# A change to a kernel

A Trainium2 kernel in raw Bass for eight cores. Each change is traced through the code before it is run; then its result is given, and at the end why.

## The inputs

The reference program's inputs, by name, type and shape, before any split over the cores:

~~~text
x: float32 [64, 64, 64, 32]
L0_conv_w1r: float32 [32, 32, 16, 16, 16]
L0_conv_w1i: float32 [32, 32, 16, 16, 16]
L0_conv_w2r: float32 [32, 32, 16, 16, 16]
L0_conv_w2i: float32 [32, 32, 16, 16, 16]
L0_conv_w3r: float32 [32, 32, 16, 16, 16]
L0_conv_w3i: float32 [32, 32, 16, 16, 16]
L0_conv_w4r: float32 [32, 32, 16, 16, 16]
L0_conv_w4i: float32 [32, 32, 16, 16, 16]
L1_conv_grid: float32 [12]
L1_conv_W: float32 [32, 8]
L2_conv_W: float32 [4, 3, 3, 32, 32]
L2_conv_b: float32 [4, 32]
L3_conv_W: float32 [32, 32, 32, 32]
~~~

## The kernel

This version passes the check below. Parts that the changes do not touch are left out, as marked.

~~~python
from contextlib import ExitStack
import concourse.bass as bass
from concourse import mybir
F32 = mybir.dt.float32
BF16 = mybir.dt.bfloat16
ALU = mybir.AluOpType
ACT = mybir.ActivationFunctionType
AX_X = mybir.AxisListType.X
D = H = W = 64
C = 32
G = 16
PAIR = 2
NP = D // PAIR
# ... lines 14 to 23 left out
KNOTS, BASES, ORDER = 12, 8, 3
# ... lines 25 to 39 left out
    def sem(self, name):
        return self.ctx.enter_context(self.nc.semaphore(f"{self.tag}_{name}"))
# ... lines 42 to 60 left out
        self.s_ms = pl.sem("s_ms")
        self.s_own = pl.sem("s_own")
        self.s_pm = pl.sem("s_pm")
        self.s_dev = pl.sem("s_dev")
        self.s_dev2 = pl.sem("s_dev2")
        self.s_sq = pl.sem("s_sq")
        self.s_pv = pl.sem("s_pv")
        self.s_vr = pl.sem("s_vr")
        self.s_ve = pl.sem("s_ve")
        self.s_rstd = pl.sem("s_rstd")
        self.s_mh = pl.sem("s_mh")
def row_stats_start(dve, st, i, x):
    for g in range(G):
        ins = dve.bn_stats(st.bn[:, g, :], x[:, g * 128:g * 128 + 128])
    ins.then_inc(st.s_bn, 1)
    dve.wait_ge(st.s_bn, i + 1)
    dve.tensor_tensor(st.ms[:, :], st.bn[:, :, 1], st.bn[:, :, 4], ALU.add).then_inc(st.s_ms, 1)
    dve.wait_ge(st.s_ms, i + 1)
    dve.tensor_tensor(st.own[:, :, :], st.ms[:].unsqueeze(2).broadcast_to([128, G, PAIR]),
                      st.var[:, :, 0].unsqueeze(1).broadcast_to([128, G, PAIR]), ALU.mult).then_inc(st.s_own, 1)
def row_stats_middle(dve, st, i):
    dve.wait_ge(st.s_pm, i + 1)
    dve.tensor_tensor(st.dev[:, :, :], st.bn[:, :, 1::3], st.pm.unsqueeze(2).broadcast_to([128, G, 2]),
                      ALU.subtract).then_inc(st.s_dev, 1)
    dve.wait_ge(st.s_dev, i + 1)
    dve.scalar_tensor_tensor(st.dev2[:, :, :], st.dev[:, :, :], float(W), st.dev[:, :, :],
                             ALU.mult, ALU.mult).then_inc(st.s_dev2, 1)
    dve.wait_ge(st.s_dev2, i + 1)
    dve.tensor_tensor(st.sq[:, :, :], st.dev2[:, :, :], st.bn[:, :, 2::3], ALU.add).then_inc(st.s_sq, 1)
def row_stats_end(dve, st, i, p):
    dve.wait_ge(st.s_pv, i + 1)
    dve.tensor_reduce(st.vr[:, :, :], st.pv.rearrange("p (d g c) -> p d g c", d=PAIR, c=2), AX_X,
                      ALU.add).then_inc(st.s_vr, 1)
    if later(i):
        dve.wait_ge(st.s_rstd, i - 1)
    dve.wait_ge(st.s_vr, i + 1)
    dve.tensor_scalar(st.ve[p][:, :, :], st.vr[:, :, :], EPS, None, ALU.add).then_inc(st.s_ve, 1)
    dve.wait_ge(st.s_ve, i + 1)
    dve.transpose(st.turned[p][:], st.ve[p][:].rearrange("q d g -> q (d g)")).then_inc(st.s_turn, 1)
def row_mean_tensor(pe, st, i):
    pe.wait_ge(st.s_ms, i + 1)
    pe.matmul(st.pm, st.avg[:, :], st.ms[:, :], start=True, stop=True).then_inc(st.s_pm, 1)
def row_variance_tensor(pe, st, i):
    pe.wait_ge(st.s_sq, i + 1)
    for d2 in range(PAIR):
        ins = pe.matmul(st.pv[:, d2 * 32:d2 * 32 + 32], st.var[:, d2, :],
                        st.sq[:, :, :].rearrange("p g c -> p (g c)"), start=True, stop=True)
    ins.then_inc(st.s_pv, 1)
def row_stats_root(pool, st, i, p):
    pool.wait_ge(st.s_turn, i + 1)
    pool.tensor_tensor(st.root[p][:], st.turned[p][:, 0:1], st.mhalf[:, 0, 0:1], ALU.pow).then_inc(st.s_rstd, 1)
class ForwardStats:
    def __init__(self, pl):
        self.bn = [pl.sb(f"bn{p}", [128, G, 6]) for p in range(2)]
        self.sums = pl.sb("sums", [128, 2, G])
        self.avg_in = pl.sem("avg_in")
        self.minus_mean = [pl.sb(f"minus_mean{p}", [128, G]) for p in range(2)]
        self.dev = pl.sb("dev", [128, G, 2])
        self.dev2 = pl.sb("dev2", [128, G, 2])
        self.sq2 = pl.sb("sq2", [128, G, 2])
        self.ve = pl.sb("ve", [128, 2, G])
        self.turned = [pl.sb(f"turned{p}", [128, PAIR * G]) for p in range(2)]
        self.root = [pl.sb(f"root{p}", [128, PAIR]) for p in range(4)]
        self.rstd = pl.sb("rstd", [128, PAIR, 2 * G])
        self.mhalf = pl.sb("mhalf", [128, PAIR])
        self.avg = pl.sb("avg", [128, 128])
        self.pmv = pl.ps("pmv")[:, 0:2 * G]
        self.s_bn, self.s_ms, self.s_pmv = pl.sem("s_bn"), pl.sem("s_ms"), pl.sem("s_pmv")
        self.s_mean, self.s_dev, self.s_dev2 = pl.sem("s_mean"), pl.sem("s_dev"), pl.sem("s_dev2")
        self.s_sq2, self.s_sq = pl.sem("s_sq2"), pl.sem("s_sq")
        self.s_ve, self.s_turn, self.s_root = pl.sem("s_ve"), pl.sem("s_turn"), pl.sem("s_root")
        self.s_rstd, self.s_mh = pl.sem("s_rstd"), pl.sem("s_mh")
class Layer0:
    QUARTER = NP // 4
    RING, EARLY = 5, 4
    FIRST = RING + 2
    PIECES = 4
    ZBUFS, MOVED = 4, 8
    def __init__(self, nc, ctx, once, weights):
        pl = Places(nc, ctx, "L0")
# ... lines 141 to 146 stand in the diff
        self.w_in = [pl.sem(f"w_in{p}") for p in range(self.FIRST)]
        self.fd, self.ed = pl.sb("fd", [128, 128]), pl.sb("ed", [128, 2, 128])
        self.diag = pl.sb("diag", [128, 8])
        self.tables_in = pl.sem("tables_in")
        self.z_out = [pl.sem(f"z_out{p}") for p in range(self.ZBUFS)]
        self.read = 0
    def read_back(self, eng, spectra_dram, lo, hi, cut=0, cuts=1):
        for p in range(self.ZBUFS):
            eng.wait_ge(self.z_out[p], 64 * ((hi + self.ZBUFS - 1 - p) // self.ZBUFS))
        quarter, width = lo // self.QUARTER, KW * 1024 // cuts
        rows = PAIR * (hi - lo)
        at, many = 0, 2 * rows
        eng.dma_start(self.modes[4 * at + quarter:4 * (at + many - 1) + quarter + 1:4, cut * width:(cut + 1) * width],
                      spectra_dram[quarter].rearrange("r d k s f -> (r d) (k s f)")
                      [at:at + many, cut * width:(cut + 1) * width]).then_inc(self.modes_in, 16)
        self.read += 1
    def row_of(self, image, ri):
        quarter, at = divmod(image, D // 4)
        return 4 * (ri * D // 4 + at) + quarter
    def all_in(self, eng):
        eng.wait_ge(self.modes_in, 16 * self.read)
# ... lines 168 to 175 stand in the diff
        turn, slot = divmod(half - self.FIRST, self.RING)
        return slot, (half - self.FIRST if turn == 0 else half - self.RING), turn + 2
    def weights_of(self, half):
        slot = self.place(half)[0]
        return self.once[slot - self.RING] if slot >= self.RING else self.w_buf[slot]
    def load_weights(self, eng, half):
        eng.dma_start(self.weights_of(half)[:, :], self.weights[half]).then_inc(self.w_in[self.place(half)[0]], 16)
    def load_piece(self, eng, half, piece):
        eng.dma_start(self.weights_of(half)[piece::self.PIECES], self.weights[half][piece::self.PIECES]
                      ).then_inc(self.w_in[self.place(half)[0]], 16)
    def loaded(self, half):
        slot, _, times = self.place(half)
        return self.w_in[slot], 16 * (self.PIECES + times - 1)
def phase_forward(nc, x, consts, spectra_dram, l0):
    with ExitStack() as ctx:
        pl = Places(nc, ctx, "A")
        BUFS = 5
        last, (once, turned) = l0.w_buf[l0.EARLY], l0.once
        X = [once[:, 0:ROW], once[:, ROW:2 * ROW], last[:, 0:ROW], last[:, ROW:2 * ROW], pl.sb("x4", [128, ROW])[:]]
        XN = [turned[:, p * ROW:(p + 1) * ROW] for p in range(2)]
        rows = [pl.sb(f"rows{p}", [128, G, 2, PAIR * KHP]) for p in range(2)]
        ZBUFS = l0.ZBUFS
        Z = [pl.sb(f"z{p}", [128, PAIR, KHP, 2, G // 2]) for p in range(ZBUFS)]
        fh = pl.sb("fh", [128, 2 * PAIR * KHP])
        fw = pl.sb("fw", [128, 2, 128])
        P_h = [pl.ps(f"ph{b}") for b in range(3)]
        P_z = [[pl.ps(f"pz{p}{half}") for half in range(2)] for p in range(2)]
        st = ForwardStats(pl)
        s_const = pl.sem("const")
        x_in = [pl.sem(f"x_in{p}") for p in range(BUFS)]
        z_out = l0.z_out
        s_xn = {"act": pl.sem("xn_act"), "pool": pl.sem("xn_pool")}
        s_h, s_rows, s_w, s_z = pl.sem("h"), pl.sem("rows"), pl.sem("w"), pl.sem("z")
        xv = x.rearrange("(n d) h w c -> n h d (w c)", d=PAIR)
        block = ctx.enter_context(nc.Block())
        STEPS = NP + 3
        BANKS = [(0, 6), (6, 11), (11, 16)]
        ON_ACT = 8
        PIECE_AT = {2 + 7 * i // 4: divmod(i, l0.PIECES) for i in range(l0.EARLY * l0.PIECES)}
        READ_AT = {hi + 4 + cut: (hi - l0.QUARTER, hi, cut) for hi in (8, 16, 24) for cut in range(4)}
        def store(eng, n, signs):
            p, (quarter, at) = n % ZBUFS, divmod(n, l0.QUARTER)
            eng.wait_ge(s_z, 2 * (n + 1))
            for sign in signs:
                for ri in range(2):
                    lo = sign * 64 + ri * 32
                    dst = spectra_dram[quarter, ri, at * PAIR:(at + 1) * PAIR, :, sign]
# ... lines 223 to 229 stand in the diff
                for d2 in range(PAIR):
                    row = l0.row_of(n * PAIR + d2, ri)
# ... lines 232 to 238 stand in the diff
                sp.dma_start(X[s % BUFS], xv[s]).then_inc(x_in[s % BUFS], 16)
            load(0)
            sp.dma_start(st.avg[:], consts["avg"]).then_inc(st.avg_in, 16)
            load(1)
            for dst, name in ((fh, "fh0"), (fw, "fw0")):
                sp.dma_start(dst[:], consts[name]).then_inc(s_const, 16)
            load(2)
            for s in range(STEPS):
                if s + 3 < NP:
                    if s + 3 >= BUFS:
                        for e in s_xn.values():
                            sp.wait_ge(e, s + 3 - BUFS + 1)
                    load(s + 3)
                if s == 4:
                    for dst, name in ((l0.fd, "fd0"), (l0.ed, "ed0"), (l0.diag, "diag8")):
                        sp.dma_start(dst[:], consts[name]).then_inc(l0.tables_in, 16)
                if NP - 2 <= s <= NP:
                    for e in s_xn.values():
                        sp.wait_ge(e, NP - 3)
                    for piece in ((0,), (1,), (2, 3))[s - NP + 2]:
                        l0.load_piece(sp, l0.EARLY, piece)
# ... lines 260 to 270 stand in the diff
                sp.wait_ge(e, NP)
            for piece in range(l0.PIECES):
                l0.load_piece(sp, l0.RING, piece)
            l0.moved_in(sp, NP - 2)
        @block.scalar
        def _(act):
            def keep_rows(n, b):
                lo, hi = BANKS[b]
                act.wait_ge(s_h, len(BANKS) * n + b + 1)
                if b == 0 and n >= 2:
                    act.wait_ge(s_w, n - 1)
                act.activation(rows[n % 2][:, lo:hi].rearrange("p g r n -> p (g r n)"),
                               P_h[b][:, 0:(hi - lo) * 2 * PAIR * KHP], ACT.Copy).then_inc(s_rows, 1)
            for s in range(NP + 1):
                if s >= 1:
                    keep_rows(s - 1, 0)
                if s < NP:
                    act.wait_ge(st.s_mean, s + 1)
                    if s >= 2:
                        act.wait_ge(s_h, len(BANKS) * (s - 1))
                    for g in range(ON_ACT):
                        ins = act.activation(XN[s % 2][:, g * 128:g * 128 + 128].rearrange("p (c w) -> p c w", c=2),
                                             X[s % BUFS].rearrange("p (w g c) -> p g c w", g=G, c=2)[:, g],
                                             ACT.Identity, bias=st.minus_mean[s % 2][:, g:g + 1])
                    ins.then_inc(s_xn["act"], 1)
# ... lines 296 to 303 stand in the diff
                pool.wait_ge(st.s_turn, n + 1)
                if n >= 4:
                    pool.wait_ge(st.s_rstd, PAIR * (n - 3))
                pool.tensor_tensor(st.root[n % 4][:], st.turned[n % 2][:, 0:PAIR], st.mhalf[:], ALU.pow).then_inc(st.s_root, 1)
            pool.memset(st.mhalf[:], -0.5).then_inc(st.s_mh, 1)
            pool.wait_ge(st.s_mh, 1)
            for n in range(NP):
                pool.wait_ge(st.s_mean, n + 1)
                if n >= 2:
                    pool.wait_ge(s_h, len(BANKS) * (n - 1))
                pool.tensor_tensor(XN[n % 2][:, ON_ACT * 128:].rearrange("p (g c w) -> p g c w", c=2, w=W),
                                   X[n % BUFS].rearrange("p (w g c) -> p g c w", g=G, c=2)[:, ON_ACT:],
                                   st.minus_mean[n % 2][:, ON_ACT:].unsqueeze(2).unsqueeze(3)
                                   .broadcast_to([128, G - ON_ACT, 2, W]), ALU.add).then_inc(s_xn["pool"], 1)
# ... lines 318 to 323 stand in the diff
                p = m % ZBUFS
                dve.wait_ge(st.s_root, m + 1)
                if m >= 1:
                    dve.wait_ge(s_z, 2 * m)
                for d2 in range(PAIR):
                    dve.transpose(st.rstd[:, d2], st.root[m % 4][:, d2:d2 + 1].broadcast_to([128, 2 * G])
                                  ).then_inc(st.s_rstd, 1)
                dve.wait_ge(st.s_rstd, PAIR * (m + 1))
                dve.wait_ge(s_w, m + 1)
                stored = len([n for n in range(min(m, NP - l0.MOVED)) if n % ZBUFS == p])
                if stored:
                    dve.wait_ge(z_out[p], 64 * stored)
                moved = len([n for n in range(NP - l0.MOVED, m) if n % ZBUFS == p])
                if moved:
                    dve.wait_ge(l0.moved[p], 16 * 8 * moved)
                for half in range(2):
                    dve.tensor_tensor(Z[p][:, :, :, half].rearrange("p d h g -> p g d h"),
                                      P_z[m % 2][half][:, 0:8 * PAIR * KHP].rearrange("p (g d h) -> p g d h", g=8, d=PAIR),
                                      st.rstd[:, :, half * 8:half * 8 + 8].rearrange("p d g -> p g d").unsqueeze(3)
                                      .broadcast_to([128, 8, PAIR, KHP]), ALU.mult).then_inc(s_z, 1)
            for s in range(STEPS):
                k, m = s - 1, s - 3
                if s < NP:
                    dve.wait_ge(x_in[s % BUFS], 16 * (s // BUFS + 1))
                    xg = X[s % BUFS].rearrange("p (w g c) -> p g w c", g=G, c=2)
                    for g in range(G):
                        ins = dve.bn_stats(st.bn[s % 2][:, g, :], xg[:, g])
                    ins.then_inc(st.s_bn, 1)
                    dve.wait_ge(st.s_bn, s + 1)
                    dve.tensor_tensor(st.sums[:, 0], st.bn[s % 2][:, :, 1], st.bn[s % 2][:, :, 4], ALU.add).then_inc(st.s_ms, 1)
                if m >= 0:
                    spectra(m)
                if s <= NP:
                    dve.wait_ge(st.s_pmv, s + 1)
                if s < NP:
                    dve.tensor_tensor(st.dev[:, :, :], st.bn[s % 2][:, :, 1::3], st.pmv[:, 0:G].unsqueeze(2).broadcast_to([128, G, 2]),
                                      ALU.subtract).then_inc(st.s_dev, 1)
                if 0 <= k < NP:
                    if k >= 1:
                        dve.wait_ge(st.s_turn, k)
                    dve.tensor_scalar(st.ve[:], st.pmv[:, G:2 * G].unsqueeze(1).broadcast_to([128, 2, G]), 1.0 / W, EPS,
                                      ALU.mult, ALU.add).then_inc(st.s_ve, 1)
                if s < NP:
                    dve.wait_ge(st.s_dev, s + 1)
                    dve.scalar_tensor_tensor(st.dev2[:, :, :], st.dev[:, :, :], float(W), st.dev[:, :, :],
                                             ALU.mult, ALU.mult).then_inc(st.s_dev2, 1)
                if 0 <= k < NP:
                    dve.wait_ge(st.s_ve, k + 1)
                    if k >= 2:
                        dve.wait_ge(st.s_root, k - 1)
                    dve.transpose(st.turned[k % 2][:], st.ve[:].rearrange("p a g -> p (a g)")).then_inc(st.s_turn, 1)
                if s < NP:
                    dve.wait_ge(st.s_dev2, s + 1)
                    dve.tensor_tensor(st.sq2[:, :, :], st.dev2[:, :, :], st.bn[s % 2][:, :, 2::3], ALU.add).then_inc(st.s_sq2, 1)
                    if s >= 2:
                        for e in s_xn.values():
                            dve.wait_ge(e, s - 1)
                    dve.tensor_scalar(st.minus_mean[s % 2][:, :], st.pmv[:, 0:G], -1.0, None, ALU.mult).then_inc(st.s_mean, 1)
                    dve.wait_ge(st.s_sq2, s + 1)
                    dve.tensor_tensor(st.sums[:, 1], st.sq2[:, :, 0], st.sq2[:, :, 1], ALU.add).then_inc(st.s_sq, 1)
        @block.tensor
        def _(pe):
            pe.wait_ge(st.avg_in, 16)
            def averages(s):
                lo, hi = (0 if s < NP else G), (2 * G if s >= 1 else G)
                if s < NP:
                    pe.wait_ge(st.s_ms, s + 1)
                if s >= 1:
                    pe.wait_ge(st.s_sq, s)
                    pe.wait_ge(st.s_mean, s)
                    pe.wait_ge(st.s_dev, s)
                if s >= 2:
                    pe.wait_ge(st.s_ve, s - 1)
                pe.matmul(st.pmv[:, lo:hi], st.avg[:, :], st.sums[:].rearrange("p a g -> p (a g)")[:, lo:hi],
                          start=True, stop=True).then_inc(st.s_pmv, 1)
            def over_h(n, b):
                if b == 0:
                    pe.wait_ge(s_xn["act"], n + 1)
                    pe.wait_ge(s_xn["pool"], n + 1)
                if n >= 1:
                    pe.wait_ge(s_rows, len(BANKS) * (n - 1) + b + 1)
                lo, hi = BANKS[b]
                width = 2 * PAIR * KHP
                for g in range(lo, hi):
                    ins = pe.matmul(P_h[b][:, (g - lo) * width:(g - lo + 1) * width], XN[n % 2][:, g * 128:g * 128 + 128],
# ... lines 409 to 419 left out
            for s in range(NP + 2):
                if s <= NP:
# ... lines 422 to 424 left out
                if 1 <= s <= NP:
# ... lines 426 to 428 left out
                if 1 <= s <= NP:
# ... lines 430 to 433 left out
        pl = Places(nc, ctx, "B")
# ... lines 435 to 593 left out
class LayerConstants:
    KG = KNOTS // 4
    def __init__(self, nc, ctx, while_made, consts, params):
        pl, tmp = Places(nc, ctx, "K", side="right"), Places(nc, while_made, "M", side="right")
# ... lines 598 to 682 left out
    def conv_bias(self, dve):
        self.own_channel(dve, self.bias)
        pairs = self.BT[:].rearrange("q (g e) -> q g e", e=2)
        self.link(dve, dve.tensor_reduce(self.both[:], pairs, AX_X, ALU.add))
        self.link(dve, dve.scalar_tensor_tensor(pairs, self.both[:].unsqueeze(2).broadcast_to([128, G, 2]), -0.5, pairs,
                                                ALU.mult, ALU.add))
        self.own_channel(dve, self.apart)
    def knot_products(self, dve):
# ... lines 691 to 693 left out
        def gap(a, b):
            lo = KNOTS * a + b
            return flat[:, lo:lo + (KNOTS + 1) * (BASES - 1) + 1:KNOTS + 1]
# ... lines 697 to 732 left out
def phase_images(nc, x, keep, conv3_w, images_dram, spectra3_dram, mixed_dram, out):
    with ExitStack() as ctx:
        pl = Places(nc, ctx, "C")
# ... lines 736 to 865 left out
        def copies(eng, i, lo, hi, at, cols, sem):
            for k, w4 in [divmod(n, 4) for n in range(lo, hi)]:
# ... lines 868 to 873 left out
        def store_z(eng, i, p, channels):
# ... lines 875 to 877 left out
            for c2 in channels:
                for ri in range(2):
                    lo = c2 * 64 + ri * 32
                    at = i % PART_PAIRS * PAIR * M3
                    eng.dma_start(spectra3_dram[i // PART_PAIRS, :, :, c2, ri, at:at + PAIR * M3],
                                  Z[p][lo:lo + 32]).then_inc(z_out[p], 16)
# ... lines 884 to 1281 left out
        def _(pe):
# ... lines 1283 to 1327 left out
            def conv(i, b):
                if b == 0:
                    pe.wait_ge(s_sg, 2 * i + 2)
                lo, bank = b * 512, block_bank("x3", i, b)
                blocks = range(max(4 * b - 1, 0), min(4 * b + 5, 16))
                for blk in blocks:
                    c0 = max((4 * blk - 1) * C, lo)
                    c1 = min((4 * blk + 5) * C, lo + 512)
                    off = (4 * blk - 1) * C
                    for dh in range(3):
                        ins = pe.matmul(bank[:, c0 - lo:c1 - lo], SG[:, blk, PAIR * dh:PAIR * dh + 128],
# ... lines 1339 to 1640 left out
~~~

## The check

Each version is built for the chip and then run in the instruction-level simulator with its race detector on. The run must end, and the outputs must be finite and agree with the reference within bounds. A version can fail by a data race, a semaphore race, a deadlock, NaN or inf, wrong values, a read of memory that it has not written, or a refusal by the build. The simulator fills memory that was never written with NaN and refuses most reads of bytes that still belong to an earlier tile.

## Change 1, to the kernel above

~~~diff
--- before.py
+++ after.py
@@ -141,6 +141,7 @@
         self.weights = weights
         self.modes = pl.sb("modes", [128, KW * 1024])
         self.modes_in, self.moved = pl.sem("modes_in"), [pl.sem(f"moved{p}") for p in range(self.ZBUFS)]
+        self.moved_pool = [pl.sem(f"moved_pool{e}") for e in range(2)]
         self.w_buf = [pl.sb(f"w{p}", [128, 4096]) for p in range(self.RING)]
         right = Places(nc, once, "L0", side="right")
         self.once = [right.sb(f"once{p}", [128, 4096]) for p in range(self.FIRST - self.RING)]
@@ -168,8 +169,12 @@
         self.moved_in(eng, NP)
     def moved_in(self, eng, pairs):
         for p in range(self.ZBUFS):
-            ours = [n for n in range(NP - self.MOVED, pairs) if n % self.ZBUFS == p]
-            eng.wait_ge(self.moved[p], 16 * 8 * len(ours))
+            ours = [n for n in range(NP - self.MOVED, min(pairs, NP - 3)) if n % self.ZBUFS == p]
+            more = [n for n in (NP - 2, NP - 1) if n < pairs and n % self.ZBUFS == p]
+            eng.wait_ge(self.moved[p], 16 * (8 * len(ours) + 4 * len(more)))
+        eng.wait_ge(self.moved_pool[0], 16 * 8)
+        if pairs > NP - 2:
+            eng.wait_ge(self.moved_pool[1], 16 * 4 * (pairs - (NP - 2)))
     def place(self, half):
         if half < self.FIRST:
             return half, None, 1
@@ -223,7 +228,7 @@
                     eng.dma_start(dst.rearrange("d k f -> k d f"),
                                   Z[p][lo:lo + 32, :, sign:sign + M].rearrange("k d h a g -> k d (h a g)")
                                   ).then_inc(z_out[p], 16)
-        def move(eng, n, sign):
+        def move(eng, n, sign, sem):
             eng.wait_ge(s_z, 2 * (n + 1))
             for ri in range(2):
                 lo = sign * 64 + ri * 32
@@ -232,7 +237,7 @@
                     dst = l0.modes[row:row + 1, :].rearrange("o (k f) -> o k f", k=32)
                     eng.dma_start(dst[:, :, sign * 256:sign * 256 + 256],
                                   Z[n % ZBUFS][lo:lo + 32, d2, sign:sign + M].rearrange("k h a g -> k (h a g)")
-                                  ).then_inc(l0.moved[n % ZBUFS], 16)
+                                  ).then_inc(sem, 16)
         @block.sync
         def _(sp):
             def load(s):
@@ -260,11 +265,11 @@
                 if 3 <= s < NP + 3 - l0.MOVED:
                     store(sp, s - 3, (0, 1))
                 if s >= NP + 3 - l0.MOVED:
-                    for sign in (0, 1) if s - 3 < NP - 2 else (0,):
-                        move(sp, s - 3, sign)
+                    for sign in (0, 1) if s - 3 < NP - 3 else ():
+                        move(sp, s - 3, sign, l0.moved[(s - 3) % ZBUFS])
                 if s in PIECE_AT:
                     l0.load_piece(sp, *PIECE_AT[s])
-                if s in READ_AT:
+                if s in READ_AT and s < NP - 4:
                     lo, hi, cut = READ_AT[s]
                     l0.read_back(sp, spectra_dram, lo, hi, cut, 4)
             for e in s_xn.values():
@@ -296,8 +301,11 @@
                 if s >= 1:
                     keep_rows(s - 1, 1)
                     keep_rows(s - 1, 2)
+                if s in READ_AT and s >= NP - 4:
+                    lo, hi, cut = READ_AT[s]
+                    l0.read_back(act, spectra_dram, lo, hi, cut, 4)
             for n in (NP - 2, NP - 1):
-                move(act, n, 1)
+                move(act, n, 1, l0.moved[n % ZBUFS])
         @block.gpsimd
         def _(pool):
             def root(n):
@@ -318,6 +326,10 @@
                 if n >= 1:
                     root(n - 1)
             root(NP - 1)
+            for sign in range(2):
+                move(pool, NP - 3, sign, l0.moved_pool[0])
+            for n in (NP - 2, NP - 1):
+                move(pool, n, 0, l0.moved_pool[1])
         @block.vector
         def _(dve):
             def spectra(m):
~~~

### Trace

1. Hunks in order:
   - `moved_pool`: two new semaphores.
   - `moved_in`: new counts on `moved[0..3]`, plus waits on `moved_pool[0]` and `moved_pool[1]`.
   - `move`: takes the semaphore as an argument.
   - Sync: moves only pairs below `NP - 3`, and reads back only for `s < NP - 4`.
   - Scalar: issues the remaining read-backs inside its loop, and passes `l0.moved[n % ZBUFS]` to its two moves.
   - Gpsimd: after `root(NP - 1)`, moves pair `NP - 3` with both signs, and pairs `NP - 2`, `NP - 1` with sign 0.

2. Constants: D = 64 and PAIR = 2 give NP = 32, QUARTER = 8, STEPS = 35, MOVED = 8, ZBUFS = 4. The moved pairs are 24..31. One `move` call issues ri x d2 = 4 DMAs, so it adds 64.

3. Is every pair moved exactly once per sign?
   - Sync runs s = 27..34, n = 24..31. `s - 3 < NP - 3` keeps both signs for n = 24..28 and nothing for 29, 30, 31.
   - Gpsimd takes 29 with signs 0 and 1, and 30 and 31 with sign 0. Scalar takes 30 and 31 with sign 1.
   - That makes 5*8 + 8 + 8 + 8 = 64 DMAs, which is 8 per pair. Complete, with no overlap.

4. Totals per semaphore.
   - `moved[0]`: n = 24, 28, so 256. `moved[1]`: n = 25, so 128.
   - `moved[2]`: n = 26 gives 128, and n = 30 sign 1 gives 64, so 192. `moved[3]`: n = 27 and 31, so 192.
   - `moved_pool[0]`: 128. `moved_pool[1]`: 64 + 64 = 128.

5. `moved_in(eng, NP)`: `ours` over 24..28 has 2, 1, 1, 1 members. `more` has 0, 0, 1, 1. The waits are 256, 128, 16*(8+4) = 192 and 192, then 128 and 16*4*2 = 128. All equal the totals. `moved_in(sp, NP - 2)`, pairs = 30: `more` is empty, so the waits are 256, 128, 128, 128, then `moved_pool[0]` 128; the `if` is false. Everything is reachable.

6. Can the wait `moved[2] >= 128` be met by a mix of sync's n = 26 and scalar's n = 30? The Trainium skill (DMA: Bandwidth & Descriptors) warns that two in-flight DMAs sharing a semaphore can fill each other's count. Scalar's move of 30 waits `s_z >= 62`. The vector engine produces that only after `spectra(30)`, where `moved = len([n for n in range(NP - l0.MOVED, m) if n % ZBUFS == p])` is 1 and `dve.wait_ge(l0.moved[p], 16 * 8 * moved)` demands 128. So 128 is full before any later increment. `moved[3]` works the same way through m = 31, and `moved[0]` through m = 28. Closed.

7. `moved_pool[1]` carries 30 and 31 together and can mix. The printed calls wait on it only for 128, the whole total. `moved_pool[0]` carries only pair 29 and is waited on at its total. No partial wait exists in the printed lines.

8. Do the vector engine's waits before overwriting Z still cover the readers?
   - m = 28, Z[0]: previous n = 24 is on sync, `moved[0]` 128.
   - m = 29, Z[1]: n = 25, `moved[1]` 128. m = 30: n = 26. m = 31: n = 27.
   - The wait never has to include 29, 30 or 31, because no later m reuses their buffers. The gpsimd moves therefore need no vector wait.

9. Gpsimd reading Z: `eng.wait_ge(s_z, 2 * (n + 1))` is 60 for 29, 62 for 30 and 64 for 31. Each `spectra` adds 2 on one engine, so both halves of Z are written. For the destination, `row_of` for images 58..63 gives quarter 3, rows 4*(ri*16+at)+3, and the column sets split by sign. Every row and sign pair is distinct. The DMA goes from SBUF to SBUF with the views that sync used, and touches no PSUM. A plain copy from the Pool queue is allowed.

10. Could gpsimd block something? Its moves follow `root(NP - 1)`. `s_z` 64 needs `spectra(31)`, which needs `s_root` 32, already issued by gpsimd. Nothing in the gpsimd compute loop comes after the moves. Sync's final `moved_in` waits on gpsimd, and gpsimd waits on no sync action beyond the earlier loads, stores and moves. No cycle.

11. Read-backs. The READ_AT keys are 12..15, 20..23 and 28..31. `s < 28` leaves sync the first eight. Scalar's loop is `range(NP + 1)`, 0..32, so it reaches 28..31, all with hi = 24. `self.read` ends at 12, and 12 DMAs add 192 to `modes_in`. Could an `all_in` be traced between the sync block and the scalar block, with a count of 8? No printed line of `phase_forward` calls it there.

12. Is the data ready for scalar's read? `64 * ((24 + 3 - p) // 4)` is 384 for each p. Stores of n = 0..23 give six per buffer at 64 each, 384, the whole total. So the DRAM writes have landed, and `eng` is now scalar, which makes the wait itself. Destination rows are quarter 2: 2, 6, ..., 126. Sync's earlier reads hit quarters 0 and 1, and the moves hit quarter 3. Disjoint; the four cuts split the columns.

13. Does scalar's new wait at s = 28 deadlock? It needs the store of n = 23 (sync s = 26), hence `spectra(23)`, hence `s_w` 24 and `keep_rows(23)`, which scalar issued at s = 24. Sync at s <= 26 waits for xn up to 26 + 3 - 5 + 1 = 25; scalar gave 28 before this point. No cycle.

14. Did sync lose ordering by dropping the waits on `s_z` for 29..31? What follows is `load_piece` of RING into `once[0]`, the memory of X[0] and X[1]. It is guarded by `sp.wait_ge(e, NP)` on both xn semaphores. X is read by `bn_stats`, scalar and gpsimd, and xn implies `s_mean`, which follows `s_bn`. The pieces into `w_buf[4]` keep their wait of 29, covering uses s = 27 and 28 of X[2] and X[3]. Closed by those waits.

15. Reuse of phase A's space after the block: pair 29 is still awaited by sync through `moved_pool[0]`, as it was through `moved[1]`. Pairs 30 and 31 were not awaited by that call before, and `moved_in(eng, NP)` covers them on every semaphore. Phase B's allocations are left out.

16. Two more semaphores are small against the 256 on the core, of which some are reserved, though the total in use cannot be formed here.

17. Weighing: counts, buffers and orderings all close. The riskiest new access is gpsimd's DMA reading Z[1] for pair 29 into `modes`. It is closed by `eng.wait_ge(s_z, 2 * (n + 1))` before it and by `eng.wait_ge(self.moved_pool[0], 16 * 8)` after it. What remains is the unprinted start of phase B. The forecast is a pass.

Verdict before the run: it passes the check (chance of passing: 87 in 100).

### Result

The version passed the check. It also gave the right result on a Trainium2 chip.

## Why change 1 passed

A near version failed with a semaphore race:

~~~text
SemaphoreRace: SP (I-3631) waits for semaphore $105 L0_moved_pool >= 128, which can be met by Pool (I-1154) (incremented it to 16), Pool (I-1155) (incremented it to 32), Pool (I-1156) (incremented it to 48), Pool (I-1157) (incremented it to 64), Pool (I-1159) (incremented it to 80), Pool (I-1160) (incremented it to 96), Pool (I-1161) (incremented it to 112), Pool (I-1162) (incremented it to 128) and also by Pool (I-1164) (incremented it to 144), Pool (I-1165) (incremented it to 160), Pool (I-1166) (incremented it to 176), Pool (I-1167) (incremented it to 192), Pool (I-1169) (incremented it to 208), Pool (I-1170) (incremented it to 224), Pool (I-1171) (incremented it to 240), Pool (I-1172) (i [cut]
~~~

From that version to this one:

~~~diff
--- before.py
+++ after.py
@@ -142,5 +142,5 @@
         self.modes = pl.sb("modes", [128, KW * 1024])
         self.modes_in, self.moved = pl.sem("modes_in"), [pl.sem(f"moved{p}") for p in range(self.ZBUFS)]
-        self.moved_pool = pl.sem("moved_pool")
+        self.moved_pool = [pl.sem(f"moved_pool{e}") for e in range(2)]
         self.w_buf = [pl.sb(f"w{p}", [128, 4096]) for p in range(self.RING)]
         right = Places(nc, once, "L0", side="right")
@@ -173,5 +173,7 @@
             more = [n for n in (NP - 2, NP - 1) if n < pairs and n % self.ZBUFS == p]
             eng.wait_ge(self.moved[p], 16 * (8 * len(ours) + 4 * len(more)))
-        eng.wait_ge(self.moved_pool, 16 * (8 + 4 * (pairs - (NP - 2))))
+        eng.wait_ge(self.moved_pool[0], 16 * 8)
+        if pairs > NP - 2:
+            eng.wait_ge(self.moved_pool[1], 16 * 4 * (pairs - (NP - 2)))
     def place(self, half):
         if half < self.FIRST:
@@ -326,7 +328,7 @@
             root(NP - 1)
             for sign in range(2):
-                move(pool, NP - 3, sign, l0.moved_pool)
+                move(pool, NP - 3, sign, l0.moved_pool[0])
             for n in (NP - 2, NP - 1):
-                move(pool, n, 0, l0.moved_pool)
+                move(pool, n, 0, l0.moved_pool[1])
         @block.vector
         def _(dve):
~~~

The easiest place to break was the semaphore that counts Pool's moves. The two calls `move(pool, NP - 3, sign, ...)`, one per sign, issue 4 DMAs each, adding 128 together. The sign 0 moves of pairs 30 and 31 add 4 DMAs each, another 128. Of Pool's moves, sync's `l0.moved_in(sp, NP - 2)` needs only pair 29, and it waits for 128.

In the near version all 16 DMAs raised one `moved_pool`. Before pair 30, Pool waits only on `s_z` at 62, not for pair 29 to land, so nothing orders the later increments after SP's wait or after the increments that it counts. The message shows this: the wait for 128 can be met by I-1154 to I-1162 (to 128) and also by I-1164 onward (144 and up). That the rule is enforced comes from the message. The Trainium skill's "DMA: Bandwidth & Descriptors" page gives the reason: with two DMAs in flight on one semaphore, early engine completions of the later one can fill the count before the earlier has landed.

Here `l0.moved_pool[0]` receives only pair 29, so 128 is its whole total. `l0.moved_pool[1]` mixes pairs 30 and 31, but `if pairs > NP - 2` skips it for sync, and `moved_in(eng, NP)` waits for 128, again the whole total. The near version on a chip: not run.

The trace in hindsight. The forecast was right. Step 7 decided it: each Pool semaphore is waited on only at its total. Steps 4 and 5 supply the matching counts, and step 6 closes the sharing on `moved[2]` and `moved[3]` through the vector engine's waits.

Step 13 has one false count: "scalar gave 28 before this point". The read-back at s = 28 stands after that trip's activations, so scalar has issued 29 increments of `s_xn["act"]`, for s = 0..28. Sync needs 25, so the conclusion holds.

Steps 15 and 16 rested on left-out lines: phase B's start and the full semaphore count. The pass settles both for the build and simulator, and the chip gave the right result.

To carry over. When DMAs move to another queue, list for each shared semaphore every wait below its final total, and check that later increments on it are ordered after that wait or after the increments that it counts; otherwise give the awaited group its own semaphore.
